# A change to a kernel

A Trainium2 kernel in Tile for eight cores. Each change is traced through the code before it is run; then its result is given, and at the end why.

## The inputs

From the reference program:

~~~python
kernel_name = 'mk_vit_tower_cls_d1_tok_img512_r4_f68a9a'
~~~

The reference program's inputs, by name, type and shape, before any split over the cores:

~~~text
x: bfloat16 [8, 32, 32, 29]
cls_tok: bfloat16 [1, 1, 128]
L0_tok_W: bfloat16 [29, 128]
L0_attn_qkv_w: bfloat16 [384, 128]
L0_attn_qkv_b: bfloat16 [384]
L0_attn_out_w: bfloat16 [128, 128]
L0_attn_out_b: bfloat16 [128]
L0_ffn_ln1_g: bfloat16 [128]
L0_ffn_ln1_b: bfloat16 [128]
L0_ffn_wq: bfloat16 [128, 128]
L0_ffn_wk: bfloat16 [128, 128]
L0_ffn_wv: bfloat16 [128, 128]
L0_ffn_wo: bfloat16 [128, 128]
L0_ffn_ln2_g: bfloat16 [128]
L0_ffn_ln2_b: bfloat16 [128]
L0_ffn_wr: bfloat16 [128, 64]
L0_ffn_w1: bfloat16 [64, 128, 512]
L0_ffn_b1: bfloat16 [64, 512]
L0_ffn_w2: bfloat16 [64, 512, 128]
L0_ffn_b2: bfloat16 [64, 128]
~~~

## The kernel

This version passes the check below. Parts that the changes do not touch are left out, as marked.

~~~python
import math
from contextlib import ExitStack
import numpy as np
import concourse.bass as bass
from concourse import mybir
from concourse.bass import IndirectOffsetOnAxis
from concourse.libnrt import PhysicalAddress, get_dma_mask_from_physical
from concourse.replica_groups import logical_to_physical_core_id
F32 = mybir.dt.float32
BF = mybir.dt.bfloat16
F16 = mybir.dt.float16
I32 = mybir.dt.int32
U32 = mybir.dt.uint32
AF = mybir.ActivationFunctionType
OP = mybir.AluOpType
AX = mybir.AxisListType
EPS = 1e-5
C1, C2 = 0.0, 25.0
LO, HI = 1e-25, 1e25
NT = 9
SQ = 1025
S = 64
NSTAT = 64 * S
OVB = 128
XW = 130
MAXOV = 31
NSLOT = NSTAT + MAXOV * OVB
def input_shard_spec():
    return {"x": (("core_a", "core_b", "hbm"), None, None, None)}
def _consts():
# ... lines 31 to 53 left out
    f["s1"] = np.tile((np.arange(64) * S + 1).astype(np.float32)[None], (128, 1))
    f["ds0"] = np.tile((NSTAT - S - np.arange(64) * S).astype(np.float32)[None], (128, 1))
    f["iob"] = np.tile(np.arange(32, dtype=np.float32)[None], (128, 1))
# ... lines 57 to 60 left out
    f["mq"] = mq
    f["eps"] = np.full((128, 1), EPS, np.float32)
    f["eps2"] = np.full((128, 1), EPS * EPS, np.float32)
    dest = np.arange(128)[:, None, None] * 18 + np.arange(2)[None, None, :] * 9 + np.arange(9)[None, :, None]
    f["dest"] = np.ascontiguousarray(dest.astype(np.int32)).view(np.float32).reshape(128, 18)
# ... lines 66 to 78 left out
def kernel(tc, ins, outs):
    nc = tc.nc
    out = outs[0]
    V, A, PE, G = nc.vector, nc.scalar, nc.tensor, nc.gpsimd
# ... lines 83 to 99 left out
    with es:
# ... lines 101 to 104 left out
        dr = es.enter_context(tc.tile_pool(name="dr", bufs=1, space=bass.MemoryType.DRAM))
        def SB(shape, dt, name, **kw):
            return sb.tile(shape, dt, name=name, **kw)
        def big():
            return ps_s.tile([128, 2, 512], F32, name="big")
        def ctile(shape, dt=F32):
            return ps_c.tile(shape, dt, name="ct")
        spare = [True, 0]
        class View:
            def __init__(self, ap):
                self.ap = ap
            def __getitem__(self, k):
                return self.ap if isinstance(k, slice) and k == slice(None) else self.ap[k]
        def mis(shape, dt=F32):
            spare[1] += 1
            if not spare[0] or spare[1] % 4 == 0:
                return ps_m.tile(shape, dt, name="mis")
# ... lines 122 to 131 left out
                ap = ap.rearrange("p (a b c) -> p a b c", a=shape[1], b=shape[2])
            return View(ap)
        xs = SB([128, 8, 29], BF, "xs", tag="t_Pc")
        nc.sync.dma_start(out=xs[:], in_=ins["x"][0].rearrange("a b f -> (a b) f").rearrange("(p i) f -> p i f", p=128))
        hcst = SB([128, nh], F16, "hcst")
        nc.scalar.dma_start(out=hcst[:], in_=hdat[:, :])
        pet = SB([128, 1024], F32, "pet", tag="t_W5b")
        nc.sync.dma_start(out=pet[:], in_=pedat[:, :])
        Wt = SB([29, 128], BF, "Wt")
        nc.scalar.dma_start(out=Wt[:], in_=ins["L0_tok_W"][:, :])
        qw = SB([128, 3, 128], BF, "qw", tag="t_cum")
        nc.scalar.dma_start(out=qw[:], in_=ins["L0_attn_qkv_w"].rearrange("(a p) d -> p a d", p=128))
        rows = SB([1, 4, 384], BF, "rows", tag="t_xm")
        nc.sync.dma_start(out=rows[:, 0, :], in_=ins["L0_attn_qkv_b"][:].unsqueeze(0))
        nc.sync.dma_start(out=rows[:, 1, 0:128], in_=ins["cls_tok"][0])
        fcst = SB([128, nf], F32, "fcst")
        nc.scalar.dma_start(out=fcst[:], in_=fdat[:, :])
        nc.sync.dma_start(out=rows[:, 1, 128:256], in_=ins["L0_attn_out_b"][:].unsqueeze(0))
        for j, k in enumerate(("L0_ffn_ln1_g", "L0_ffn_ln1_b", "L0_ffn_ln2_g")):
            nc.sync.dma_start(out=rows[:, 2, j * 128:(j + 1) * 128], in_=ins[k][:].unsqueeze(0))
        nc.sync.dma_start(out=rows[:, 3, 0:128], in_=ins["L0_ffn_ln2_b"][:].unsqueeze(0))
        ow = SB([128, 128], BF, "ow", tag="t_Tc")
        nc.sync.dma_start(out=ow[:], in_=ins["L0_attn_out_w"][:, :])
        fw = SB([128, 4, 128], BF, "fw")
        for j, k in enumerate(("wq", "wk", "wv", "wo")):
            nc.sync.dma_start(out=fw[:, j, :], in_=ins["L0_ffn_" + k][:, :])
        wrb = SB([128, 64], BF, "wrb")
        nc.sync.dma_start(out=wrb[:], in_=ins["L0_ffn_wr"][:, :])
        b1 = SB([64, 512], BF, "b1")
        nc.sync.dma_start(out=b1[:], in_=ins["L0_ffn_b1"][:, :])
        b2 = SB([64, 128], BF, "b2")
        nc.sync.dma_start(out=b2[:], in_=ins["L0_ffn_b2"][:, :])
        pid = nc.sync.partition_id()
        ltm = SB([128, 8], F32, "ltm")
        nc.sync.dma_start(out=ltm[:], in_=ltab[bass.ds(pid, 1), :].broadcast_to([128, 8]))
        def fcc(k):
            o, w = fo[k]
            return fcst[:, o:o + w]
        def hcc(k):
            o, w = ho[k]
            return hcst[:, o:o + w]
        id16, id32 = hcc("id16"), fcc("id32")
        idb = SB([128, 128], BF, "idb")
        V.tensor_copy(idb[:], id16)
        onesb = SB([1, 128], BF, "onesb")
        V.memset(onesb[:], 1.0)
        zb = SB([128, 9, XW], BF, "zb")
        V.memset(zb[:], 0.0)
        V.tensor_copy(zb[:, :, 128:130], fcc("none").bitcast(BF).unsqueeze(1).broadcast_to([128, 9, 2]))
        zr = SB([128, 128], BF, "zr")
        V.memset(zr[:], 0.0)
        xb = dr.tile([NSLOT, XW], BF, name="xb")
        yt = dr.tile([128 * 18, 128], BF, name="yt")
        def fill_xb():
            nc.sync.dma_start(out=xb[:].rearrange("(p a k) d -> p a (k d)", p=128, k=9), in_=zb[:].rearrange("p k d -> p (k d)").unsqueeze(1).broadcast_to([128, NSLOT // (128 * 9), 9 * XW]))
        px = mis([29, 8, 128], BF)
        for i in range(8):
            PE.transpose(px[:, i, :], xs[:, i, :], idb[:])
        xT = SB([29, 8, 128], BF, "xT", tag="t_cT")
        V.tensor_copy(xT[:], px[:])
        H = SB([128, NT, 128], F32, "H", tag="t_H")
        V.memset(H[:, 8, :], 0.0)
        V.tensor_copy(H[0:1, 8, :], rows[:, 1, 0:128])
        pe = pet[:].rearrange("p (i d) -> p i d", d=128)
        for c in range(2):
            ph = mis([128, 4, 128])
            for i in range(4):
                PE.matmul(ph[:, i, :], lhsT=xT[:, 4 * c + i, :], rhs=Wt[:], start=True, stop=True)
            V.tensor_tensor(out=H[:, 4 * c:4 * c + 4, :], in0=ph[:], in1=pe[:, 4 * c:4 * c + 4, :], op=OP.add)
        def pad_w(name, src3):
            t = SB([128, 2, 8, 32], BF, name, tag="t_" + name)
            V.memset(t[:], 0.0)
            for j in range(2):
                V.tensor_copy(t[:, j, :, 0:16], src3(j))
            return t
        pw = mis([128, 384], BF)
        for a in range(3):
            PE.transpose(pw[:, a * 128:(a + 1) * 128], qw[:, a, :], idb[:])
        pwv = pw[:].rearrange("p (h j c) -> p h j c", h=8, j=3)
        wqk1 = pad_w("wqk1", lambda j: pwv[:, :, j, :])
        wv1 = SB([128, 8, 16], BF, "wv1")
        V.tensor_copy(wv1[:], pwv[:, :, 2, :])
        fwv = fw[:].rearrange("p j (h c) -> p j h c", h=8)
        wqk2 = pad_w("wqk2", lambda j: fwv[:, j, :, :])
        pw = mis([128, 128], BF)
        PE.transpose(pw[:], ow[:], idb[:])
        wo1 = SB([128, 128], BF, "wo1")
        V.tensor_copy(wo1[:], pw[:])
        wrf = SB([128, 64], F32, "wrf")
        V.tensor_copy(wrf[:], wrb[:])
        brow = SB([1, 2, 8, 32], BF, "brow", tag="t_M")
        V.memset(brow[:], 0.0)
        rv = rows[:, 0, :].rearrange("o (h j c) -> o h j c", h=8, j=3)
        for j in range(2):
            V.tensor_copy(brow[:, j, :, 0:16], rv[:, :, j, :])
        vrow = SB([1, 8, 16], BF, "vrow")
        V.tensor_copy(vrow[:], rv[:, :, 2, :])
        pcol = mis([128, 8])
        bflat = brow[:].rearrange("o j h c -> o (j h c)")
        for q in range(4):
            PE.matmul(pcol[:, q:q + 1], lhsT=bflat[:, q * 128:(q + 1) * 128], rhs=onesb[:, 0:1], start=True, stop=True)
        for q in range(3):
            PE.matmul(pcol[:, 4 + q:5 + q], lhsT=rows[:, 2, q * 128:(q + 1) * 128], rhs=onesb[:, 0:1], start=True, stop=True)
        PE.matmul(pcol[:, 7:8], lhsT=rows[:, 3, 0:128], rhs=onesb[:, 0:1], start=True, stop=True)
        cols = SB([128, 8], F32, "cols")
        V.tensor_copy(cols[:], pcol[:])
        V.tensor_tensor(out=cols[:, 0:4], in0=cols[:, 0:4], in1=fcc("bc1"), op=OP.add)
        bias2 = fcc("bc2")
        g1c, b1c, g2c, b2c = (cols[:, 4 + q:5 + q] for q in range(4))
        pb = mis([128, 256])
        PE.matmul(pb[:, 0:128], lhsT=onesb[:], rhs=vrow[:].rearrange("o h c -> o (h c)"), start=True, stop=True)
        PE.matmul(pb[:, 128:256], lhsT=onesb[:], rhs=rows[:, 1, 128:256], start=True, stop=True)
        vbo = SB([128, 256], F32, "vbo")
        V.tensor_copy(vbo[:], pb[:])
        b1T = SB([128, 4, 64], BF, "b1T")
        pm = mis([128, 4, 64], BF)
        for c in range(4):
            PE.transpose(pm[:, c, :], b1[:, c::4], idb[0:64, 0:64])
        V.tensor_copy(b1T[:], pm[:])
        w1g, w2g = [], []
        def alloc_w(g):
            kw = ({"tag": "t_W5a"}, {"tag": "t_W5b"}) if g == 5 else ({"bufs": 5}, {"bufs": 5})
            w1g.append(SB([128, 8, 512], BF, "w1", **kw[0]))
            w2g.append(SB([128, 8, 512], BF, "w2", **kw[1]))
        def load_w(g, parts=1, p=None, eng=nc.sync):
            if len(w1g) == g:
                alloc_w(g)
            n = 8 // parts
            for k in range(2 * parts) if p is None else [p]:
                a = n * (k // 2)
                e = slice(g * 8 + a, g * 8 + a + n)
                if k % 2 == 0:
                    d_ = eng.dma_start(out=w1g[g][:, a:a + n], in_=ins["L0_ffn_w1"][e].rearrange("e d f -> d e f"))
                else:
                    d_ = eng.dma_start(out=w2g[g][:, a:a + n], in_=ins["L0_ffn_w2"][e].rearrange("e (p c) d -> p e (c d)", c=4))
                if eng is nc.scalar:
                    tc.keep_in_program_order(d_)
        for g in range(5):
            if g == 2:
                fill_xb()
            load_w(g)
        st = SB([128, NT, 6], F32, "st")
        mv = SB([128, NT, 2], F32, "mv")
        rst = SB([128, NT, 2], F32, "rst")
        lnv = SB([128, NT, 2], F32, "lnv")
        CH = ([8, 0, 1, 2, 3], [4, 5], [6, 7])
        CR = ((0, 4), (4, 6), (6, 8))
        C0 = ([8, 0, 1, 2, 3], [4, 5, 6, 7])
        def ln_stats(X, tiles, second=False):
            for i in tiles:
                V.bn_stats(out=st[:, i, :], in_=X[:, i, :])
                V.bn_aggr(out=mv[:, i, :], in_=st[:, i, :])
            rng = [(min(tiles), max(t for t in tiles if t < 8) + 1)] + ([(8, 9)] if 8 in tiles else [])
            for a, b in rng:
                A.activation(lnv[:, a:b, 0], mv[:, a:b, 1], AF.Ln, bias=fcc("eps"))
                if second:
                    A.activation(lnv[:, a:b, 1], mv[:, a:b, 1], AF.Ln, bias=fcc("eps2"), scale=1.0 + EPS)
                    A.activation(rst[:, a:b, :], lnv[:, a:b, :], AF.Exp, scale=-0.5)
                else:
                    A.activation(rst[:, a:b, 0], lnv[:, a:b, 0], AF.Exp, scale=-0.5)
        def normed(dst, X, i, which=0, eng=None):
            (eng or V).tensor_scalar(out=dst, in0=X[:, i, :], scalar1=mv[:, i, 0:1], scalar2=rst[:, i, which:which + 1], op0=OP.subtract, op1=OP.mult)
        class L:
            pass
        lay = []
        QKa = SB([128, 2, 4, SQ], F16, "QKa", tag="t_QK")
        for l in range(2):
            o = L()
            o.QK = QKa[:, l]
            o.Va = SB([128, 8, 8, 17], F16, "Va%d" % l, tag="t_Va%d" % l)
            V.memset(o.Va[:, :, :, 16:17], 1.0)
            o.XT = SB([128, SQ + 3], F16, "XT%d" % l, tag="t_XT%d" % l)
            o.Vc = SB([128, 8, 17], F32, "Vc%d" % l)
            V.memset(o.Vc[:, :, 16:17], 1.0)
            o.Qbd = SB([128, 2, 4], F16, "Qbd%d" % l)
            o.Kbd = SB([128, 2, 4], F16, "Kbd%d" % l)
            o.Pk = SB([128, 8, 8], F32, "Pk%d" % l)
            o.Pq = SB([128, 8, 8], BF, "Pq%d" % l)
            o.Pcc = SB([1, 8], F32, "Pcc%d" % l)
            lay.append(o)
        CK = SB([128, 2, 1224], F32, "CK", tag="t_W5b")
        ck = CK[:, 0, 0:1088].rearrange("p (i h k) -> p i h k", i=8, h=8)
        cq = SB([8, 136], F32, "cq")
        lsum = SB([128, 2, NT, 8], F32, "lsum")
        V.memset(lsum[:], 1.0)
        lay[0].w, lay[0].wv, lay[0].bias, lay[0].vb = wqk1, wv1[:], cols, vbo[:, 0:128]
        lay[1].w, lay[1].wv, lay[1].bias, lay[1].vb = wqk2, fw[:, 2, :], bias2, None
        def qkv(l, c):
            o = lay[l]
            w = o.w[:].rearrange("p j h c -> p (j h c)")
            if c == 0:
                pm = mis([128, 4])
                for q in range(4):
                    PE.matmul(pm[:, q:q + 1], lhsT=w[:, q * 128:(q + 1) * 128], rhs=o.XT[:, 1024:1025], start=True, stop=True)
                V.tensor_tensor(out=o.QK[:, :, 1024], in0=pm[:], in1=o.bias[:, 0:4], op=OP.add)
            a, b = CR[c] if l else (4 * c, 4 * c + 4)
            n = b - a
            for q in (0, 2, 1, 3):
                pt = mis([128, n * 128])
                PE.matmul(pt[:], lhsT=w[:, q * 128:(q + 1) * 128], rhs=o.XT[:, a * 128:b * 128], start=True, stop=True)
                if l == 0 and q != 0:
                    A.activation(o.QK[:, q, a * 128:b * 128], pt[:], AF.Identity, bias=o.bias[:, q:q + 1])
                else:
                    V.tensor_scalar(out=o.QK[:, q, a * 128:b * 128], in0=pt[:], scalar1=o.bias[:, q:q + 1], scalar2=None, op0=OP.add)
            pm = mis([128, n, 8, 16])
            for i in range(n):
                PE.matmul(pm[:, i, :, :], lhsT=o.XT[:, (a + i) * 128:(a + i + 1) * 128], rhs=o.wv, start=True, stop=True)
            if o.vb is None:
                V.tensor_copy(o.Va[:, a:b, :, 0:16], pm[:])
            else:
                V.tensor_tensor(out=o.Va[:, a:b, :, 0:16], in0=pm[:], in1=o.vb.rearrange("p (h c) -> p h c", h=8).unsqueeze(1).broadcast_to([128, n, 8, 16]), op=OP.add)
            if c == 0:
                pm = mis([128, 8, 16])
                PE.matmul(pm[:], lhsT=o.XT[:, 1024:1025].broadcast_to([128, 128]), rhs=o.wv, start=True, stop=True)
                if o.vb is None:
                    V.tensor_copy(o.Vc[:, :, 0:16], pm[:])
                else:
                    V.tensor_tensor(out=o.Vc[:, :, 0:16], in0=pm[:], in1=o.vb.rearrange("p (h c) -> p h c", h=8), op=OP.add)
        def attn_small(l):
            o = lay[l]
            for g in range(2):
                V.tensor_scalar(out=o.Qbd[:, g, :], in0=hcc("m4"), scalar1=o.QK[:, g, 1024:1025], scalar2=None, op0=OP.mult)
                V.tensor_scalar(out=o.Kbd[:, g, :], in0=hcc("m4"), scalar1=o.QK[:, 2 + g, 1024:1025], scalar2=None, op0=OP.mult)
            pm = mis([128, 9, 2, 4])
            for t in range(8):
                for g in range(2):
                    PE.matmul(pm[:, t, g, :], lhsT=o.QK[:, 2 + g, t * 128:(t + 1) * 128], rhs=o.Qbd[:, g, :], start=True, stop=True)
            for g in range(2):
                PE.matmul(pm[0:1, 8, g, :], lhsT=o.QK[:, 2 + g, 1024:1025], rhs=o.Qbd[:, g, :], start=True, stop=True)
            A.activation(o.Pq[:], pm[:, 0:8].rearrange("p t g h -> p t (g h)"), AF.Exp, scale=0.25)
            A.activation(o.Pcc[:], pm[0:1, 8].rearrange("p g h -> p (g h)"), AF.Exp, scale=0.25)
            pm = mis([128, 8, 2, 4])
            for t in range(8):
                for g in range(2):
                    PE.matmul(pm[:, t, g, :], lhsT=o.QK[:, g, t * 128:(t + 1) * 128], rhs=o.Kbd[:, g, :], start=True, stop=True)
            A.activation(o.Pk[:], pm[:].rearrange("p t g h -> p t (g h)"), AF.Exp, scale=0.25)
            V.tensor_tensor(out=ck, in0=o.Pk[:].unsqueeze(3).broadcast_to([128, 8, 8, 17]), in1=o.Vc[:].unsqueeze(1).broadcast_to([128, 8, 8, 17]), op=OP.mult)
        def attention(l, done):
            o = lay[l]
            if l == 0:
                pairs = [(q, g, t) for q in range(4) for a in (0, 4) for g in range(2) for t in (a, a + 2)]
            else:
                pairs = [(0, g, t) for ts in ((0, 2), (4,), (6,)) for g in range(2) for t in ts]
                pairs += [(q, g, t) for q in range(1, 4) for g in range(2) for t in range(0, 8, 2)]
            cts, left, pts = {}, [16] * 4, {}
            def emit_s(m):
                q, g, t = pairs[m]
                for k in range(2):
                    pts[2 * m + k] = big()
                for u in range(2):
                    for j in range(4):
                        r = 32 * j
                        PE.matmul(pts[2 * m + j // 2][:, j % 2, 256 * u:256 * u + 256], lhsT=o.QK[r:r + 32, 2 + g, (t + u) * 128:(t + u + 1) * 128], rhs=o.QK[r:r + 32, g, q * 256:(q + 1) * 256], start=True, stop=True)
            emit_s(0)
            for n in range(2 * len(pairs)):
                q, g, t = pairs[n // 2]
                if n == (12 if l else 6):
                    attn_small(l)
                    ctx_cls(l)
                P = SB([128, 2, 512], BF, "P", tag="P", bufs=4)
                A.activation(P[:], pts[n][:], AF.Exp, scale=0.25)
                if n % 2 == 0 and n // 2 + 1 < len(pairs):
                    emit_s(n // 2 + 1)
                if q not in cts:
                    cts[q] = ctile([128, 2, 8, 17])
                    PE.matmul(cts[q][:].rearrange("p i h k -> p (i h k)"), lhsT=zr[:], rhs=o.QK[:, 0, 0:272], start=True, stop=False, skip_group_check=True)
                left[q] -= 1
                for j in range(2):
                    h = 4 * g + 2 * (n % 2) + j
                    for u in range(2):
                        for i in range(2):
                            z = 256 * u + i * 128
                            PE.matmul(cts[q][:, i, h, :], lhsT=P[:, j, z:z + 128], rhs=o.Va[:, t + u, h, :], start=False, stop=(left[q] == 0 and j == 1 and u == 1 and i == 1), skip_group_check=True)
                if left[q] == 0:
                    ctx_norm(l, cts[q], q)
                    if q == 3:
                        spare[0] = l == 1
                    if q:
                        done(q - 1)
        cs = CK[:, 1].rearrange("p (i h k) -> p i h k", i=9, h=8)
        V.memset(cs[:, 8], 1.0)
        rc = SB([128, NT, 8], F32, "rc")
        cn = SB([128, NT, 128], F16, "cn", tag="t_cn")
        cT = SB([128, SQ + 3], F16, "cT", tag="t_cT")
        def ctx_norm(l, ct, q):
            a = 2 * q
            V.tensor_tensor(out=cs[:, a:a + 2].rearrange("p i h k -> p (i h k)"), in0=ct[:].rearrange("p i h k -> p (i h k)"), in1=ck[:, a:a + 2].rearrange("p i h k -> p (i h k)"), op=OP.add)
            norm_tiles(l, a, a + 2)
        def ctx_cls(l):
            o = lay[l]
            pm = mis([8, 136])
            for t in range(8):
                PE.matmul(pm[:], lhsT=o.Pq[:, t, :], rhs=o.Va[:, t].rearrange("p h k -> p (h k)"), start=(t == 0), stop=(t == 7))
            V.tensor_tensor(out=cq[:], in0=pm[:], in1=fcc("m817")[0:8, :], op=OP.mult)
            pm = mis([1, 136])
            PE.matmul(pm[:], lhsT=fcc("ones")[0:8, :], rhs=cq[:], start=True, stop=True)
            V.tensor_tensor(out=cs[0:1, 8], in0=o.Pcc[:].unsqueeze(2).broadcast_to([1, 8, 17]), in1=o.Vc[0:1], op=OP.mult)
            V.tensor_tensor(out=cs[0:1, 8].rearrange("p h k -> p (h k)"), in0=cs[0:1, 8].rearrange("p h k -> p (h k)"), in1=pm[:], op=OP.add)
            norm_tiles(l, 8, 9)
        def norm_tiles(layer, a, b):
            V.tensor_copy(lsum[:, layer, a:b, :], cs[:, a:b, :, 16])
            V.reciprocal(rc[:, a:b, :], lsum[:, layer, a:b, :])
            V.tensor_tensor(out=cn[:, a:b].rearrange("p i (h k) -> p i h k", h=8), in0=cs[:, a:b, :, 0:16], in1=rc[:, a:b].unsqueeze(3).broadcast_to([128, b - a, 8, 16]), op=OP.mult)
        def trs(src, tiles, dst, ident, dt, gc=None, bc=None, off=None, co=1024):
            def ev(d, p):
                if gc is None:
                    V.tensor_copy(d, p)
                else:
                    V.tensor_scalar(out=d, in0=p, scalar1=gc, scalar2=bc, op0=OP.mult, op1=OP.add)
            if 8 in tiles:
                pm = mis([128, 2], dt)
                PE.transpose(pm[:, 0:1], src[0:1, 8, :], ident[0:1, 0:1])
                ev(dst[:, co:co + 1], pm[:, 0:1])
            a, n = min(tiles), len([t for t in tiles if t < 8])
            pm = mis([128, n, 128], dt)
            for i in range(n):
                PE.transpose(pm[:, i, :], src[:, a + i, :], ident)
            o = a * 128 if off is None else off
            ev(dst[:, o:o + n * 128], pm[:].rearrange("p i d -> p (i d)"))
        def tr16(src, tiles, dst, *sc):
            trs(src, tiles, dst, id16, F16, *sc)
        def proj(cTt, w, tiles, dst, addin):
            if 8 in tiles:
                pm = mis([1, 128])
                PE.matmul(pm[:], lhsT=cTt[:, 1024:1025], rhs=w, start=True, stop=True)
                V.tensor_tensor(out=dst[0:1, 8, :], in0=pm[:], in1=addin[0:1, 8, :], op=OP.add)
            a, n = min(tiles), len([t for t in tiles if t < 8])
            pm = mis([128, n, 128])
            for i in range(n):
                PE.matmul(pm[:, i, :], lhsT=cTt[:, (a + i) * 128:(a + i + 1) * 128], rhs=w, start=True, stop=True)
            V.tensor_tensor(out=dst[:, a:a + n, :], in0=pm[:], in1=addin[:, a:a + n, :], op=OP.add)
        xh = SB([128, NT, 128], F16, "xh", tag="t_xh")
        HX = SB([128, 2, NT, 128], F32, "HX", tag="t_W5a")
        Hb = HX[:, 0]
        h1 = SB([128, NT, 128], F32, "h1")
        V.memset(h1[:, 8], 0.0)
        xx = HX[:, 1]
        x1 = SB([128, NT, 128], F32, "x1", tag="t_H")
        xo = SB([128, NT, 128], F32, "xo")
        V.memset(xo[:, 8], 0.0)
        x2T = SB([128, 516], F32, "x2T")
        xm = SB([128, NT, 2, XW], BF, "xm", tag="t_xm")
        V.tensor_copy(xm[:, :, :, 128:130], fcc("dest").bitcast(BF).rearrange("p (i k t) -> p i k t", i=9, k=2))
        lg = SB([128, NT, 64], F32, "lg")
        V.memset(lg[:, 8], 0.0)
        for c, tl in enumerate(C0):
            ln_stats(H, tl)
            for i in tl:
                normed(xh[:, i, :], H, i, 0, G if i % 4 == 1 else V)
            tr16(xh, tl, lay[0].XT)
            qkv(0, c)
        V.memset(Hb[:, 8], 0.0)
        G.tensor_tensor(out=Hb[:, 0:8], in0=H[:, 0:8], in1=vbo[:, 128:256].unsqueeze(1).broadcast_to([128, 8, 128]), op=OP.add)
        V.tensor_tensor(out=Hb[0:1, 8], in0=H[0:1, 8], in1=vbo[0:1, 128:256], op=OP.add)
        def mid(c):
            tl = CH[c]
            tr16(cn, tl, cT)
            proj(cT, wo1[:], tl, h1, Hb)
            ln_stats(h1, tl, second=True)
            for i in tl:
                normed(x1[:, i, :], h1, i, 1)
            trs(x1, tl, lay[1].XT, id32, F32, g1c, b1c)
            qkv(1, c)
            for i in tl:
                normed(xx[:, i, :], h1, i, 0)
        def tail(c):
            tl = CH[c]
            tr16(cn, tl, cT)
            proj(cT, fw[:, 3, :], tl, xo, xx)
            ln_stats(xo, tl)
            for i in tl:
                normed(x1[:, i, :], xo, i, 0)
            trs(x1, tl, x2T, id32, F32, g2c, b2c, 0, 512)
            if 8 in tl:
                pm = mis([1, 64])
                PE.matmul(pm[:], lhsT=x2T[:, 512:513], rhs=wrf[:], start=True, stop=True)
                V.tensor_copy(lg[0:1, 8, :], pm[:])
            a, b = CR[c]
            n = b - a
            pm = mis([128, n, 64])
            for i in range(n):
                PE.matmul(pm[:, i, :], lhsT=x2T[:, i * 128:(i + 1) * 128], rhs=wrf[:], start=True, stop=True)
            V.tensor_copy(lg[:, a:b, :], pm[:])
            for a_, b_ in ([(8, 9)] if c == 0 else []) + [CR[c]]:
                G.tensor_tensor(out=xo[:, a_:b_], in0=xo[:, a_:b_], in1=h1[:, a_:b_], op=OP.add)
            for i in tl:
                V.tensor_copy(xm[:, i, :, 0:128], x1[:, i, :].unsqueeze(1).broadcast_to([128, 2, 128]))
        m8 = SB([128, NT, 8], F32, "m8")
        M = SB([128, NT, 64], F16, "M", tag="t_M")
        cum = SB([128, 8, 64], F16, "cum", tag="t_cum")
        Tc = SB([128, 4, 64], F16, "Tc", tag="t_Tc")
        sl = SB([128, NT, 64], F32, "sl")
        tm = SB([128, NT, 64], F32, "tm", tag="t_xh")
        sA = SB([128, 2, NT], F32, "sA")
        ix = SB([128, 2, NT], I32, "ix")
        ixu = ix[:].bitcast(U32)
        nbi = SB([64, 3], I32, "nbi")
        nbf = SB([64, 3], F16, "nbf")
        nbc = SB([64, 3], F16, "nbc")
        inc = SB([64, 2], F32, "inc")
        ind = SB([64, 2, 32], F16, "ind")
        oh = SB([64, 32], F16, "oh")
        Rb = SB([128, 3, 64], F32, "Rb")
        DD = SB([128, 3, 64], F32, "DD")
        Th = SB([128, 3, 64], F32, "Th")
        Pc = SB([128, 4, 64], F32, "Pc", tag="t_Pc")
        ones16 = hcc("ones16")
        def free_group(inst, grp):
            inst = inst.ins if hasattr(inst, "ins") and not isinstance(inst.ins, list) else inst
            tc.declare_no_dep(inst, group=grp, reason="rows written are distinct")
            tc.add_to_no_dep_group(grp, inst)
        def route(c):
            a, b = CR[c]
            n = b - a
            tl = CH[c]
            rngs = [(a, b)] + ([(8, 9)] if c == 0 else [])
            for i in tl:
                V.max(out=m8[:, i, :], in_=lg[:, i, :])
            for p, q in rngs:
                V.tensor_tensor(out=M[:, p:q], in0=lg[:, p:q], in1=m8[:, p:q, 1].unsqueeze(2).broadcast_to([128, q - p, 64]), op=OP.is_ge)
            if c == 0:
                V.tensor_scalar(out=M[:, 8], in0=M[:, 8], scalar1=fcc("row0"), scalar2=None, op0=OP.mult)
                V.tensor_copy(cum[:, 0], M[:, 8])
            else:
                V.memset(cum[:, a], 0.0)
            for i in range(a + 1, b):
                V.tensor_tensor(out=cum[:, i], in0=cum[:, i - 1], in1=M[:, i - 1], op=OP.add)
            V.tensor_tensor(out=Tc[:, c], in0=cum[:, b - 1], in1=M[:, b - 1], op=OP.add)
            def gate_exp():
                for p, q in rngs:
                    V.tensor_tensor(out=lg[:, p:q], in0=lg[:, p:q], in1=m8[:, p:q, 0].unsqueeze(2).broadcast_to([128, q - p, 64]), op=OP.subtract)
                    A.activation(lg[:, p:q], lg[:, p:q], AF.Exp)
                    G.tensor_tensor(out=lg[:, p:q], in0=lg[:, p:q], in1=M[:, p:q], op=OP.mult)
            pm = mis([64, 2])
            for k in range(c + 1):
                PE.matmul(pm[:, 0:1], lhsT=Tc[:, k], rhs=ones16[:, 0:1], start=(k == 0), stop=(k == c))
            V.tensor_scalar(out=nbi[:, c:c + 1], in0=pm[:, 0:1], scalar1=float(OVB - 1 - S), scalar2=float(OVB - 1), op0=OP.add, op1=OP.max)
            V.tensor_scalar(out=nbi[:, c:c + 1], in0=nbi[:, c:c + 1], scalar1=7, scalar2=None, op0=OP.arith_shift_right)
            V.tensor_copy(nbc[:, c:c + 1], nbi[:, c:c + 1])
            if c:
                V.tensor_tensor(out=nbf[:, c:c + 1], in0=nbc[:, c:c + 1], in1=nbc[:, c - 1:c], op=OP.subtract)
            else:
                V.tensor_copy(nbf[:, 0:1], nbi[:, 0:1])
            pP = mis([128, n, 64])
            PE.matmul(pP[:], lhsT=hcc("U"), rhs=Tc[:, c].unsqueeze(1).broadcast_to([128, n, 64]), start=True, stop=False)
            for k in range(c):
                PE.matmul(pP[:], lhsT=ones16, rhs=Tc[:, k].unsqueeze(1).broadcast_to([128, n, 64]), start=False, stop=False)
            PE.matmul(pP[:], lhsT=id16, rhs=cum[:, a:b], start=False, stop=True)
            if not spare[0]:
                V.tensor_copy(Pc[:, 0:n], pP[:])
                pP = Pc[:, 0:n]
            else:
                pP = pP[:]
            pq = mis([128, 136])
            PE.matmul(pq[:, 0:64], lhsT=nbf[:, c:c + 1].broadcast_to([64, 128]), rhs=hcc("U")[0:64, 0:64], start=True, stop=(c == 0))
            for k in range(c):
                PE.matmul(pq[:, 0:64], lhsT=nbf[:, k:k + 1].broadcast_to([64, 128]), rhs=ones16[0:64, 0:64], start=False, stop=False)
            if c:
                PE.matmul(pq[:, 0:64], lhsT=nbc[:, c - 1:c].broadcast_to([64, 128]), rhs=hcc("nid")[0:64, 0:64], start=False, stop=True)
                PE.matmul(pq[:, 64:128], lhsT=nbc[:, c - 1:c].broadcast_to([64, 128]), rhs=id16[0:64, 0:64], start=True, stop=True)
            PE.matmul(pq[0:64, 128:129], lhsT=hcc("Ui")[0:64, 0:64], rhs=nbf[:, c:c + 1], start=True, stop=(c == 0))
            for k in range(c):
                PE.matmul(pq[0:64, 128:129], lhsT=ones16[0:64, 0:64], rhs=nbf[:, k:k + 1], start=False, stop=(k == c - 1))
            V.tensor_scalar(out=Rb[:, c], in0=pq[:, 0:64], scalar1=float(OVB), scalar2=None, op0=OP.mult)
            V.tensor_tensor(out=DD[:, c], in0=Rb[:, c], in1=(Rb[:, c - 1] if c else fcc("ds0")), op=(OP.subtract if c else OP.add))
            if c:
                V.tensor_scalar(out=Th[:, c], in0=pq[:, 64:128], scalar1=float(OVB), scalar2=float(S), op0=OP.mult, op1=OP.add)
            s, t = sl, tm
            for p, q in rngs:
                w = q - p
                def bm(ap):
                    return ap.unsqueeze(1).broadcast_to([128, w, 64])
                if p == 8:
                    V.tensor_copy(s[:, 8], bm(fcc("s1"))[:, 0])
                else:
                    V.tensor_tensor(out=s[:, p:q], in0=pP, in1=bm(fcc("s1")), op=OP.add)
                    for k in range(c + 1):
                        if k == 0:
                            V.scalar_tensor_tensor(out=t[:, p:q], in0=pP, scalar=float(S), in1=bm(DD[:, 0]), op0=OP.is_ge, op1=OP.mult)
                        else:
                            V.tensor_tensor(out=t[:, p:q], in0=pP, in1=bm(Th[:, k]), op=OP.is_ge)
                            V.tensor_tensor(out=t[:, p:q], in0=t[:, p:q], in1=bm(DD[:, k]), op=OP.mult)
                        V.tensor_tensor(out=s[:, p:q], in0=s[:, p:q], in1=t[:, p:q], op=OP.add)
                V.tensor_tensor(out=s[:, p:q], in0=s[:, p:q], in1=M[:, p:q], op=OP.mult)
                V.tensor_reduce(out=sA[:, 0, p:q], in_=s[:, p:q], axis=AX.X, op=OP.max)
                V.tensor_scalar(out=ix[:, 0, p:q], in0=sA[:, 0, p:q], scalar1=-1.0, scalar2=None, op0=OP.add)
                V.tensor_reduce(out=sA[:, 1, p:q], in_=s[:, p:q], axis=AX.X, op=OP.add)
                V.tensor_tensor(out=sA[:, 1, p:q], in0=sA[:, 1, p:q], in1=sA[:, 0, p:q], op=OP.subtract)
                V.tensor_scalar(out=ix[:, 1, p:q], in0=sA[:, 1, p:q], scalar1=-1.0, scalar2=None, op0=OP.add)
            for i in tl:
                rws = 2 if i == 8 else 128
                for k in range(2):
                    ins_ = G.indirect_dma_start(out=xb[:], out_offset=IndirectOffsetOnAxis(ap=ixu[0:rws, k, i:i + 1], axis=0), in_=xm[0:rws, i, k, :], in_offset=None, oob_is_err=False)
                    free_group(ins_, "sc")
            gate_exp()
            V.tensor_copy(inc[:, 0:1], pq[0:64, 128:129])
            V.tensor_tensor(out=inc[:, 1:2], in0=inc[:, 0:1], in1=nbf[:, c:c + 1], op=OP.subtract)
            for q in range(2):
                V.tensor_scalar(out=ind[:, q], in0=fcc("iob")[0:64, :], scalar1=inc[:, q:q + 1], scalar2=None, op0=OP.is_ge)
            if c == 0:
                V.tensor_tensor(out=oh[:], in0=ind[:, 1], in1=ind[:, 0], op=OP.subtract)
            else:
                V.tensor_tensor(out=oh[:], in0=oh[:], in1=ind[:, 1], op=OP.add)
                V.tensor_tensor(out=oh[:], in0=oh[:], in1=ind[:, 0], op=OP.subtract)
        def done2(c):
            tail(c)
            route(c)
        rm = SB([128, NT, 8], F32, "rm")
        r4 = SB([128, 4], F32, "r4")
        hl = SB([128, 2, 8], F16, "hl")
        MP = SB([128, 2, 4, 32], F16, "MP", tag="hTo", bufs=2)
        def exact_shift(l):
            o = lay[l]
            V.memset(rm[:], 0.0)
            V.memset(MP[:], 0.0)
            for i in range(NT):
                n = 1 if i == 8 else 128
                pk = mis([128, 8])
                for g in range(2):
                    V.tensor_scalar(out=o.Kbd[:, g, :], in0=hcc("m4"), scalar1=o.QK[:, 2 + g, 1024:1025], scalar2=None, op0=OP.mult)
                    PE.matmul(pk[0:n, 4 * g:4 * g + 4], lhsT=o.QK[:, g, i * 128:i * 128 + n], rhs=o.Kbd[:, g, :], start=True, stop=True)
                V.tensor_copy(rm[0:n, i, :], pk[0:n, :])
                for h in range(8):
# ... lines 655 to 659 left out
                    V.tensor_tensor(out=rm[0:n, i, h:h + 1], in0=rm[0:n, i, h:h + 1], in1=r4[0:n, 0:1], op=OP.max)
            V.tensor_scalar(out=rm[:], in0=rm[:], scalar1=4.0 * (C2 if l else C1), scalar2=-1.0, op0=OP.add, op1=OP.mult)
            for i in range(NT):
                n = 1 if i == 8 else 128
# ... lines 664 to 667 left out
                for g in range(2):
                    pm = mis([128, 128], F16)
                    PE.transpose(pm[:, 0:n], MP[0:n, g].rearrange("p j c -> p (j c)"), id16[0:n, 0:n])
                    V.scalar_tensor_tensor(out=o.QK[:, g, i * 128:i * 128 + n], in0=o.QK[:, g, i * 128:i * 128 + n], scalar=fcc("mq"), in1=pm[:, 0:n], op0=OP.mult, op1=OP.add)
        def tower(exact):
            spare[0] = False
            if exact:
                exact_shift(0)
            attention(0, mid)
            if exact:
                exact_shift(1)
            attention(1, done2)
        tower(False)
        okt = SB([128, 2, 2 * NT * 8], F16, "okt", tag="hpo", bufs=2)
        lsf = lsum[:].rearrange("p l i h -> p (l i h)")
        V.tensor_scalar(out=okt[:, 0], in0=lsf, scalar1=LO, scalar2=None, op0=OP.is_ge)
        V.tensor_scalar(out=okt[:, 1], in0=lsf, scalar1=HI, scalar2=None, op0=OP.is_le)
        V.tensor_tensor(out=okt[:, 0], in0=okt[:, 0], in1=okt[:, 1], op=OP.mult)
        pm = mis([1, 2 * NT * 8])
        PE.matmul(pm[:], lhsT=ones16[:, 0:1], rhs=okt[:, 0], start=True, stop=True)
        okc = SB([1, 2], F32, "okc")
        oki = SB([1, 1], I32, "oki")
        V.tensor_reduce(out=okc[:, 0:1], in_=pm[:], axis=AX.X, op=OP.add)
# ... lines 691 to 707 left out
        def bc(ap, n=64):
            return ap.unsqueeze(2).broadcast_to([128, NT, n])
        def bm9(ap):
            return ap.unsqueeze(1).broadcast_to([128, NT, 64])
        cu2 = SB([128, 8, 64], F16, "cu2", tag="t_wqk1")
        V.tensor_copy(cu2[:, 0:4], cum[:, 0:4])
        V.tensor_tensor(out=cu2[:, 4:6], in0=cum[:, 4:6], in1=Tc[:, 0].unsqueeze(1).broadcast_to([128, 2, 64]), op=OP.add)
        V.tensor_tensor(out=Tc[:, 3], in0=Tc[:, 0], in1=Tc[:, 1], op=OP.add)
        V.tensor_tensor(out=cu2[:, 6:8], in0=cum[:, 6:8], in1=Tc[:, 3].unsqueeze(1).broadcast_to([128, 2, 64]), op=OP.add)
        V.tensor_tensor(out=Tc[:, 3], in0=Tc[:, 3], in1=Tc[:, 2], op=OP.add)
# ... lines 718 to 726 left out
        def gates():
            pP = mis([128, 8, 64])
            PE.matmul(pP[:], lhsT=hcc("U"), rhs=Tc[:, 3].unsqueeze(1).broadcast_to([128, 8, 64]), start=True, stop=False)
            PE.matmul(pP[:], lhsT=id16, rhs=cu2[:], start=False, stop=True)
            Pp = SB([128, NT, 64], F32, "Pp", tag="t_xh")
            V.memset(Pp[:, 8], 0.0)
            V.tensor_copy(Pp[:, 0:8], pP[:])
            E = lg
# ... lines 735 to 738 left out
            V.reciprocal(gs[:, 1], gs[:, 0])
            V.tensor_tensor(out=E[:], in0=E[:], in1=bc(gs[:, 1]), op=OP.mult)
            yield
            bs = SB([128, 8, 64], F32, "bs", tag="t_Va1")
            base = SB([128, 64], F32, "base")
            V.tensor_tensor(out=bs[:], in0=every_c[:], in1=ltm[:].unsqueeze(2).broadcast_to([128, 8, 64]), op=OP.mult)
            V.tensor_reduce(out=base[:], in_=bs[:].rearrange("p r e -> p e r"), axis=AX.X, op=OP.add)
            V.tensor_tensor(out=Pp[:], in0=Pp[:], in1=bm9(base[:]), op=OP.add)
            V.tensor_scalar(out=Pp[:], in0=Pp[:], scalar1=511.5, scalar2=None, op0=OP.is_lt)
            yield
            V.tensor_tensor(out=E[:], in0=E[:], in1=Pp[:], op=OP.mult)
            V.tensor_tensor(out=Pp[:], in0=sl[:], in1=bc(sA[:, 0]), op=OP.is_equal)
            V.tensor_tensor(out=Pp[:], in0=Pp[:], in1=E[:], op=OP.mult)
            V.tensor_reduce(out=gs[:, 2], in_=Pp[:], axis=AX.X, op=OP.add)
            V.tensor_reduce(out=gs[:, 3], in_=E[:], axis=AX.X, op=OP.add)
# ... lines 754 to 757 left out
            GT = SB([64, SQ + 3], BF, "GT", tag="t_cT")
# ... lines 759 to 766 left out
            for c in range(3):
                yield
                proj(GT, b2[:], CH[c], xo, xo)
        NU = 16
        def scatter_y(ys, idx):
            free_group(G.indirect_dma_start(out=yt[:], out_offset=IndirectOffsetOnAxis(ap=idx.bitcast(U32), axis=0), in_=ys, in_offset=None, oob_is_err=False), "sy")
        spare[0] = False
        ms = SB([128, 9216], BF, "ms", tag="t_QK")
        nx = [0]
# ... lines 776 to 778 left out
        XSL = [ms[:, k * 1040:(k + 1) * 1040].rearrange("p (n d) -> p n d", n=8) for k in range(2)]
        XSL += [xs2[:, 0], xs2[:, 1], xs3[:, 0], xs3[:, 1]]
        def fetch_x(k):
            nc.sync.dma_start(out=XSL[k], in_=xb[k * 1024:(k + 1) * 1024, :].rearrange("(g p) d -> p g d", p=128))
        def load_x(k):
            T = ms[:, 2080 + k * 1024:3104 + k * 1024].rearrange("p (n d) -> p n d", n=8)
            V.tensor_copy(idx[:, 8 * k:8 * k + 8, :], XSL[k][:, :, 128:130])
            pm = mis([128, 8, 128], BF)
            for g in range(8):
                PE.transpose(pm[:, g, :], XSL[k][:, g, 0:128], idb[:])
            A.activation(T, pm[:], AF.Identity, scale=g2c, bias=b2c)
            return T
        def load_x1(b):
            XS = SB([128, XW], BF, "XO", bufs=2)
            r0 = NSTAT + b * 128
            nc.sync.dma_start(out=XS[:], in_=xb[r0:r0 + 128, :])
            T = SB([128, 128], BF, "XOT", bufs=2)
            pm = mis([128, 128], BF)
            PE.transpose(pm[:], XS[:, 0:128], idb[:])
            A.activation(T[:], pm[:], AF.Identity, scale=g2c, bias=b2c)
            return XS, T
        regs = {}
        def ov_reg(b):
            regs[b] = nc.sync.value_load(ebi[0:1, b:b + 1], min_val=0, max_val=63)
        def ov_w(b):
            if b not in regs:
                ov_reg(b)
            r = regs[b]
            wo_ = SB([128, 2, 512], BF, "wov", bufs=4)
            nc.sync.dma_start(out=wo_[:, 0, :], in_=ins["L0_ffn_w1"][bass.ds(r, 1), :, :].rearrange("e d f -> d (e f)"))
            nc.sync.dma_start(out=wo_[:, 1, :], in_=ins["L0_ffn_w2"][bass.ds(r, 1), :, :].rearrange("e (p c) d -> p (e c d)", c=4))
            return wo_
        def ov1(b, wo_, xt):
            ph = big()
            phv = ph[:, 0, :].rearrange("p (c n) -> p c n", c=4)
            for c in range(4):
                PE.matmul(phv[:, c, :], lhsT=wo_[:, 0, c::4], rhs=xt, start=True, stop=True, skip_group_check=True)
            hp = SB([128, 4, 128], BF, "hpo", bufs=2)
            V.tensor_tensor(out=hp[:], in0=phv, in1=b1ov[:, :, b].unsqueeze(2).broadcast_to([128, 4, 128]), op=OP.add)
            hT = SB([128, 4, 128], BF, "hTo", bufs=2)
            A.activation(hT[:], hp[:], AF.Gelu_apprx_tanh)
            return hT
        def ov2(hT, wo_, ixs):
            py = ctile([128, 128])
            for c in range(4):
                PE.matmul(py[:], lhsT=hT[:, c, :], rhs=wo_[:, 1, c * 128:(c + 1) * 128], start=(c == 0), stop=(c == 3))
            ys = SB([128, 128], BF, "yso", bufs=3)
            V.tensor_copy(ys[:], py[:])
            scatter_y(ys[:], ixs)
        def st1(q, T):
            ph = big()
            phv = ph[:].rearrange("p a (c n) -> p (a c) n", c=2)
            for e in range(4):
                xc = T[:, 2 * (q % 4):2 * (q % 4) + 2, :].rearrange("p g d -> p (g d)")[:, e * 64:(e + 1) * 64]
                for c in range(4):
                    PE.matmul(phv[:, c, e * 64:(e + 1) * 64], lhsT=w1g[q // 2][:, 4 * (q % 2) + e, c::4], rhs=xc, start=True, stop=True, skip_group_check=True)
            hp = SB([128, 4, 4, 64], BF, "hp", tag="P", bufs=4)
            V.tensor_tensor(out=hp[:], in0=phv.rearrange("p c (e n) -> p c e n", e=4), in1=b1T[:, :, 4 * q:4 * q + 4].unsqueeze(3).broadcast_to([128, 4, 4, 64]), op=OP.add)
            hT = SB([128, 4, 256], BF, "hT", tag="P", bufs=4)
            A.activation(hT[:], hp[:].rearrange("p c e n -> p c (e n)"), AF.Gelu_apprx_tanh)
            return hT
        def st2(q, hT):
            py = (mis if q % 2 else ctile)([128, 2, 128])
            for g in range(2):
                for c in range(4):
                    for h in range(2):
                        e = 2 * g + h
                        PE.matmul(py[64 * h:64 * h + 64, g, :], lhsT=hT[:, c, e * 64:(e + 1) * 64], rhs=w2g[q // 2][:, 4 * (q % 2) + e, c * 128:(c + 1) * 128], start=(c == 0), stop=(c == 3), skip_group_check=True)
            ys = SB([128, 2, 128], BF, "ys", bufs=4)
            A.copy(ys[:], py[:])
            for g in range(2):
                scatter_y(ys[:, g, :], idx[:, 2 * q + g, :])
# ... lines 851 to 857 left out
        WP = {0: [(5, 0)], 1: [(5, 1)], 2: [(5, 2)], 3: [(5, 3)], 4: [(6, 0), (6, 1)], 5: [(6, 2)], 6: [(6, 3)], 7: [(7, 0)], 8: [(7, 1)], 9: [(7, 2)], 10: [(7, 3)]}
        XQ = [0, 1, 3, 5, 7, 9]
        def push(f, a):
            pend.append((f, a))
            if len(pend) > 1:
                f, a = pend.pop(0)
                f(*a)
        def do_ov(b):
            wo_ = wq[b]
            hT = ov1(b, wo_, xt[4 + b // 8][:, b % 8, :])
            push(ov2, (hT, wo_, idx[:, 32 + b, :]))
            if b >= 4:
                next(gt, None)
            if b + 4 < NU:
                wq.append(ov_w(b + 4))
# ... lines 873 to 888 left out
        with tc.If(nov > NU):
            for b in range(NU, MAXOV):
                XS, T = load_x1(b)
# ... lines 892 to 895 left out
        PT = ((0, 4), (4, 9))
# ... lines 897 to 904 left out
        for k, (a, b) in enumerate(PT):
            for i in range(a, b):
                ot = SB([128, 128], F32, "ot", bufs=2)
                V.scalar_tensor_tensor(out=ot[:], in0=yAB[k][:, 0, i - a], scalar=gs[:, 2, i:i + 1], in1=xo[:, i], op0=OP.mult, op1=OP.add)
                V.scalar_tensor_tensor(out=obs[k][:, i - a], in0=yAB[k][:, 1, i - a], scalar=gs[:, 3, i:i + 1], in1=ot[:], op0=OP.mult, op1=OP.add)
        allb = SB([128, 9216], BF, "allb", tag="t_QK")
        ev = [allb[:, 0:3584].rearrange("p (r f) -> p r f", r=7), allb[:, 3584:8064].rearrange("p (r f) -> p r f", r=7)]
        with tc.collective(replica_groups=[list(range(8))], shared_outs=[allb[:]], sems=2) as cc:
            E_ = mybir.EngineType
# ... lines 914 to 934 left out
~~~

## The check

Each version is built for the chip and then run in the instruction-level simulator with its race detector on. The run must end, and the outputs must be finite and agree with the reference within bounds. A version can fail by a data race, a semaphore race, a deadlock, NaN or inf, wrong values, a read of memory that it has not written, or a refusal by the build. The simulator fills memory that was never written with NaN and refuses most reads of bytes that still belong to an earlier tile. Tile gives a tile its slot at its first write; tiles of one tag take their slots in the order in which the code first writes them, while other ready work may be reordered; a deadlock over slots is found when the kernel is built. The race detector takes semaphore waits and drains, with what follows from them, as order. Queue order serves between TensorE's matmuls and transposes, except in the row-tile case below; on another engine it does not order a compute instruction's write after an earlier compute instruction's read, whatever the distance. It also counts as data races, when nothing orders them, two engines on one PSUM bank and 32-partition quadrant, reads included; two matmuls from different row tiles of one tiling mode into one bank and quadrant; and two Pool instructions in which different Q7 cores both read or both write the same 16 partitions, the cores being counted from each operand's start partition. A wait on an engine's compute instruction covers its earlier compute instructions. Most reads of SBUF or PSUM bytes last written under another tensor's name are refused, padding included.

## Change 1, to the kernel above

~~~diff
--- before.py
+++ after.py
@@ -283,12 +283,10 @@
                 V.bn_aggr(out=mv[:, i, :], in_=st[:, i, :])
             rng = [(min(tiles), max(t for t in tiles if t < 8) + 1)] + ([(8, 9)] if 8 in tiles else [])
             for a, b in rng:
-                A.activation(lnv[:, a:b, 0], mv[:, a:b, 1], AF.Ln, bias=fcc("eps"))
+                G.tensor_scalar(out=rst[:, a:b, 0], in0=mv[:, a:b, 1], scalar1=EPS, scalar2=-0.5, op0=OP.add, op1=OP.pow)
                 if second:
-                    A.activation(lnv[:, a:b, 1], mv[:, a:b, 1], AF.Ln, bias=fcc("eps2"), scale=1.0 + EPS)
-                    A.activation(rst[:, a:b, :], lnv[:, a:b, :], AF.Exp, scale=-0.5)
-                else:
-                    A.activation(rst[:, a:b, 0], lnv[:, a:b, 0], AF.Exp, scale=-0.5)
+                    G.tensor_scalar(out=lnv[:, a:b, 1], in0=mv[:, a:b, 1], scalar1=1.0 + EPS, scalar2=EPS * EPS, op0=OP.mult, op1=OP.add)
+                    G.tensor_scalar(out=rst[:, a:b, 1], in0=lnv[:, a:b, 1], scalar1=-0.5, scalar2=None, op0=OP.pow)
         def normed(dst, X, i, which=0, eng=None):
             (eng or V).tensor_scalar(out=dst, in0=X[:, i, :], scalar1=mv[:, i, 0:1], scalar2=rst[:, i, which:which + 1], op0=OP.subtract, op1=OP.mult)
         class L:
~~~

### Trace

1. The diff has one hunk, inside `ln_stats`.
   - The Ln activation into `lnv[:, a:b, 0]` goes. `G.tensor_scalar` now writes `rst[:, a:b, 0]` from `mv[:, a:b, 1]` as (var + EPS)^-0.5.
   - For `second`, the Ln with `eps2` and the joint Exp over `rst[:, a:b, :]` become two Pool instructions: `lnv[:, a:b, 1]` = var·(1+EPS) + EPS², then `rst[:, a:b, 1]` = that ^-0.5.
   - The `else` Exp goes. Tiles touched: `mv`, `rst`, `lnv`, all [128, 9, 2] F32 in SBUF. No tag, PSUM bank or shape changes.

2. Algebra. The old column 0 was exp(-0.5·ln(var + 1e-5)), which equals (var + 1e-5)^-0.5. The new line adds EPS, then raises to -0.5: the same value. The old column 1 was exp(-0.5·ln((1+EPS)·var + EPS²)). The new pair multiplies by 1+EPS, adds EPS², then raises to -0.5: the same value. Operand order for pow is in0 op scalar, as `op0=OP.subtract` in `normed` gives X − mean; so the base is the variance and the exponent -0.5.

3. Can the base be zero or negative? In tile 8, rows 1 to 127 are zero: `V.memset(H[:, 8, :], 0.0)`, `V.memset(h1[:, 8], 0.0)`, `V.memset(xo[:, 8], 0.0)`. Their variance is 0. Column 0 becomes (1e-5)^-0.5, about 316. Column 1 becomes (1e-10)^-0.5 = 1e5; EPS² = 1e-10 is far above fp32's smallest normal. Finite, times X − mean = 0. A variance from `bn_aggr` is not negative beyond rounding, and EPS covers column 0 as it did under Ln.

4. Ranges. For C0 chunk 0, tiles [8,0,1,2,3]: `rng` = [(0,4),(8,9)]. Chunk 1: [(4,8)]. For CH chunk 0: [(0,4),(8,9)]; chunk 1: [(4,6)]; the last: [(6,8)]. Each index that `normed` reads has `mv` written by the bn loop first and `rst[:, a:b, which]` written here. `which=1` is used only in `mid`, where `second=True`. In `tail` and the first LN only column 0 is read. No unwritten bytes: `lnv[:, :, 0]` is now never written, but its only readers were the removed Exps; the new read is of `lnv[:, a:b, 1]`, written the line before.

5. Operand legality on Pool. All operands are SBUF, so the Trainium skill's PSUM page ban on GpSimd is not met. Does the engine take `tensor_scalar`? The passing code issues it there: `normed(xh[:, i, :], H, i, 0, G if i % 4 == 1 else V)`, with subtract and mult. Immediates in place of pointers occur in V's `tensor_scalar`, and immediates need no bias tile. Whether Pool takes `OP.pow` is a separate matter: the Trainium skill does not say. No printed assertion or stated rule refuses it, and pow is an ALU op of the same instruction. This stays a residual risk.

6. Is the same-engine chain safe? `lnv[:, a:b, 1]` is written on Pool and read by the next Pool instruction. Both start at partition 0 over 128 partitions, so core k reads what core k wrote; the skill's GPSIMD page warns only about partitions written by a different core. Tile also tracks the RAW on the tile `lnv` and emits the needed wait. None of these instructions is in a critical section or a `free_group`.

7. Cross-engine order. V's `bn_aggr` writes `mv`; Pool reads it; V's `normed` reads `rst`. Tile tracks each access through `mv[...]` and `rst[...]` on named tiles and generates the semaphores, as for the ACT version. WAR: a later call rewrites `mv` and `rst` after earlier `normed` reads on V and G, also tracked. The strided [128, n] access at step 2 stays within each row.

8. Could Pool now form a cycle? Pool work in the attention phase is `G.tensor_tensor` for `Hb`, `xo`, `lg` and the scatters. In `tail`, `ln_stats` comes before that chunk's `xo` add and scatters. Program order on Pool for chunk c is stats, `xo` add, scatters, `lg` multiply, then chunk c+1's stats. An earlier scatter waits on `xm`, `ix` and `fill_xb`, none of which needs a later chunk's `rst`. No slot is allocated per call: `st`, `mv`, `rst`, `lnv` are one-time tiles. No cycle.

9. Space and tables. No tile grows. ACT loses its Ln uses here, and `fcc("eps")`, `fcc("eps2")` merely go unread. Exp stays for attention. The `normed` readers of `rst`, which waited on the removed activations, are now tied to Pool.

10. Precision. pow on Pool against Ln/Exp tables: the skill gives Exp an error of up to 165 ULP, so a direct power should be no worse. Router choices near ties could shift either way, but toward the exact value.

11. Weighing. The arithmetic matches, coverage is complete and ordering is tracked. The riskiest access is Pool's read of `lnv[:, a:b, 1]`, closed by the preceding write on the same partitions and Tile's dependency. The remaining doubt is a build refusal of pow on Pool. The forecast is a pass.

Verdict before the run: it passes the check (chance of passing: 80 in 100).

### Result

The version was refused by the build.

~~~text
AssertionError: tensor_scalar on nc.gpsimd: op0=add and op1=pow must each be one of bypass, add, subtract, mult, max, min, is_equal, is_gt, is_ge, is_le, is_lt, the Pool engine's TENSOR_SCALAR op set (neuron-cc: NCC_IXCG966 "Instruction engine check failed (Pool)"; a bit-vector op pair is a Vector-engine-only form there, NCC_IBIR766). not_equal and the bit-vector ops run on nc.vector.tensor_scalar; divide, pow, mod and abs_max on neither engine's tensor_scalar
~~~

## Trying a fix

The build refuses `tensor_scalar` on `nc.gpsimd` with op0=add and op1=pow. That is the change's line writing `rst[:, a:b, 0]`; its add is allowed, its pow is not. The later line writing `rst[:, a:b, 1]` has op0=pow and holds the same slip. The message also says that pow runs on neither engine's `tensor_scalar`, so moving the lines to `V` would not help. Step 5 weighed pow but left it open. The repair has to supply the power -0.5 from permitted ops, off ScalarE as the change intended. Pool forms the base in `lnv`; Vector makes a seed from its int32 bit pattern, 1597463007 minus half of it; Pool refines that with y = y(1.5 - 0.5xy²) three times. The columns of `st`, already consumed by `bn_aggr`, serve as scratch.

~~~diff
--- before.py
+++ after.py
@@ -284,8 +284,16 @@
             rng = [(min(tiles), max(t for t in tiles if t < 8) + 1)] + ([(8, 9)] if 8 in tiles else [])
             for a, b in rng:
-                G.tensor_scalar(out=rst[:, a:b, 0], in0=mv[:, a:b, 1], scalar1=EPS, scalar2=-0.5, op0=OP.add, op1=OP.pow)
+                w = 2 if second else 1
+                x_, y_, z_ = lnv[:, a:b, 0:w], rst[:, a:b, 0:w], st[:, a:b, 0:w]
+                G.tensor_scalar(out=lnv[:, a:b, 0], in0=mv[:, a:b, 1], scalar1=EPS, scalar2=None, op0=OP.add)
                 if second:
                     G.tensor_scalar(out=lnv[:, a:b, 1], in0=mv[:, a:b, 1], scalar1=1.0 + EPS, scalar2=EPS * EPS, op0=OP.mult, op1=OP.add)
-                    G.tensor_scalar(out=rst[:, a:b, 1], in0=lnv[:, a:b, 1], scalar1=-0.5, scalar2=None, op0=OP.pow)
+                V.tensor_copy(z_, lnv[:].bitcast(I32)[:, a:b, 0:w])
+                V.tensor_scalar(out=rst[:].bitcast(I32)[:, a:b, 0:w], in0=z_, scalar1=-0.5, scalar2=1597463007.0, op0=OP.mult, op1=OP.add)
+                for _ in range(3):
+                    G.tensor_tensor(out=z_, in0=y_, in1=y_, op=OP.mult)
+                    G.tensor_tensor(out=z_, in0=z_, in1=x_, op=OP.mult)
+                    G.tensor_scalar(out=z_, in0=z_, scalar1=-0.5, scalar2=1.5, op0=OP.mult, op1=OP.add)
+                    G.tensor_tensor(out=y_, in0=y_, in1=z_, op=OP.mult)
         def normed(dst, X, i, which=0, eng=None):
             (eng or V).tensor_scalar(out=dst, in0=X[:, i, :], scalar1=mv[:, i, 0:1], scalar2=rst[:, i, which:which + 1], op0=OP.subtract, op1=OP.mult)
~~~

No pow is left; add and mult are in the message's Pool set. The seed is off by about 3.5%, and three Newton steps bring that below fp32 rounding, also at the base 1e-10. No tile is added. Each range costs 13 or 14 Pool instructions and two Vector ones, all on tiles that Tile tracks. The new risks are the int32 views and a deadlock or value error hidden behind the refusal; both look small. Chance of passing: 84 in 100.

The patched version passed the check.

The run confirms that without pow the version builds and stays within bounds; it was not run on a chip. For the check the patch cures the fault and adds no order beyond what its data and its scratch in `st` need. It gives up the single power instruction, and Vector joins Pool for the seed. Raising only the power through the old ScalarE Ln and Exp was another place to mend, nearer to undoing the change. The seed constant and the count of three steps were not tested alone.

## Why change 1 failed

The deciding rule is the build's: each engine's `tensor_scalar` takes its own set of ops, and being an `AluOpType` member does not put an op in it. It comes from the message. Before the change `ln_stats` formed each inverse root with `A.activation`, Ln then Exp, so no Pool instruction carried the power.

On a chip. The build refuses this version, so no program exists and nothing reaches a chip.

The trace in hindsight. Step 5 went wrong. It asked the right question, then left it as a residual risk with "No printed assertion or stated rule refuses it, and pow is an ALU op of the same instruction". That takes membership of `AluOpType` for support in the instruction: by the message, pow is in neither engine's `tensor_scalar`, so the second half of the quoted sentence is false. The evidence it cited, `normed` with `G`, shows only subtract and mult, and no printed line of the kernel before the change uses `OP.pow` on any engine. That absence was a reason to lower the 80 in 100.

Step 10's "a direct power should be no worse" does not follow from the error of Exp, which says nothing of a pow on Pool, and the patched version does not use one. Step 8's Pool order omits the LN of `mid`, which also issues on Pool. Its answer of no cycle is borne out for the patched version, which puts still more Pool work in `ln_stats` and built without a deadlock.

To carry over. When a change moves arithmetic to Pool's `tensor_scalar`, check each op against that engine's own set: add, subtract, mult, max, min, bypass and the listed comparisons pass; not_equal and the bit-vector ops belong on Vector; divide, pow, mod and abs_max are refused on Pool and Vector `tensor_scalar` alike.
